# Semaphore declarations and the output-store ring of the sorted-experts phase

A Trainium2 kernel in raw Bass, reviewed for correctness before it was run.

## The reference

~~~python
import numpy as np
import jax
import jax.numpy as jnp
def _softmax(x, axis=-1):
    return jax.nn.softmax(x, axis=axis)
def _gelu(x):
    return jax.nn.gelu(x, approximate=True)
def _silu(x):
    return jax.nn.silu(x)
def _sigmoid(x):
    return jax.nn.sigmoid(x)
def _layernorm(x, axis=-1, eps=1e-05):
    m = jnp.mean(x, axis=axis, keepdims=True)
    v = jnp.var(x, axis=axis, keepdims=True)
    return (x - m) / jnp.sqrt(v + eps)
def _scatter_add(tgt, idx, src, axis=0):
    return tgt.at[idx].add(src)
def _segment_sum(src, seg, n):
    return jax.ops.segment_sum(src, seg, n)
kernel_name = 'mk_seq_postln_d2_jaxref_r8_6c1e16'
def setup_inputs(seed: int=0):
    np.random.seed(seed)
    _w = jnp.asarray
    def _L0_attn_setup():
        import jax, jax.numpy as jnp
        import numpy as np
        import math
        D_MODEL = 256
        D_STATE = 16
        EXPAND = 2
        D_INNER = D_MODEL * EXPAND
        DT_RANK = math.ceil(D_MODEL / 16)
        BATCH, SEQ_LEN = (2, 64)
        key = jax.random.key(seed)
        ks = jax.random.split(key, 6)
        x = jax.random.normal(ks[0], (BATCH, SEQ_LEN, D_INNER), dtype=jnp.float32)
        A_log = jnp.log(jax.random.uniform(ks[1], (D_INNER, D_STATE), minval=0.5, maxval=16.0, dtype=jnp.float32))
        D = jnp.ones((D_INNER,), dtype=jnp.float32)
        x_proj_w = 0.02 * jax.random.normal(ks[2], (DT_RANK + 2 * D_STATE, D_INNER), dtype=jnp.float32)
        dt_init_std = DT_RANK ** (-0.5)
        dt_proj_w = jax.random.uniform(ks[3], (D_INNER, DT_RANK), minval=-dt_init_std, maxval=dt_init_std, dtype=jnp.float32)
        dt = jnp.exp(jax.random.uniform(ks[4], (D_INNER,), dtype=jnp.float32) * (math.log(0.1) - math.log(0.001)) + math.log(0.001))
        dt = jnp.clip(dt, 0.0001, None)
        dt_proj_b = dt + jnp.log(-jnp.expm1(-dt))
        return {'x': x, 'A_log': A_log, 'D': D, 'x_proj_w': x_proj_w, 'dt_proj_w': dt_proj_w, 'dt_proj_b': dt_proj_b}
    _L0_attn_in = _L0_attn_setup()
    def _L0_ffn_setup():
        import jax, jax.numpy as jnp
        import numpy as np
        DIM = 512
        INTER = 128
        E = 16
        GROUPS = 4
        LIM = 2
        K = 2
        SHARED_INTER = 2 * INTER
        SCALE = 1.0
        key = jax.random.key(seed)
        ks = jax.random.split(key, 16)
        def n(k, shape, s=0.02):
            return jax.random.normal(k, shape, jnp.float32) * s
        return {'x': jax.random.normal(ks[0], (1, 256, DIM), jnp.float32), 'router_w': n(ks[1], (DIM, E)), 'router_b': n(ks[2], (E,)), 'router_bias': n(ks[3], (E,), 1.0), 'ew1': n(ks[4], (E, DIM, INTER)), 'eb1': n(ks[5], (E, INTER)), 'ew2': n(ks[6], (E, DIM, INTER)), 'eb2': n(ks[7], (E, INTER)), 'ew3': n(ks[8], (E, INTER, DIM)), 'eb3': n(ks[9], (E, DIM)), 'sw1': n(ks[10], (DIM, SHARED_INTER)), 'sb1': n(ks[11], (SHARED_INTER,)), 'sw2': n(ks[12], (DIM, SHARED_INTER)), 'sb2': n(ks[13], (SHARED_INTER,)), 'sw3': n(ks[14], (SHARED_INTER, DIM)), 'sb3': n(ks[15], (DIM,))}
    _L0_ffn_in = _L0_ffn_setup()
    def _L1_attn_setup():
        import jax, jax.numpy as jnp
        import numpy as np
        HIDDEN = 512
        HEADS = 32
        D_K = HIDDEN // HEADS
        key = jax.random.key(seed)
        ks = jax.random.split(key, 5)
        scale = 1.0 / np.sqrt(HIDDEN)
        x = jax.random.normal(ks[0], (2, 256, HIDDEN), dtype=jnp.float32)
        w_q = jax.random.uniform(ks[1], (HIDDEN, HIDDEN), jnp.float32, -scale, scale)
        w_k = jax.random.uniform(ks[2], (HIDDEN, HIDDEN), jnp.float32, -scale, scale)
        w_v = jax.random.uniform(ks[3], (HIDDEN, HIDDEN), jnp.float32, -scale, scale)
        w_o = jax.random.uniform(ks[4], (HIDDEN, HIDDEN), jnp.float32, -scale, scale)
        return {'x': x, 'w_q': w_q, 'w_k': w_k, 'w_v': w_v, 'w_o': w_o}
    _L1_attn_in = _L1_attn_setup()
    def _L1_ffn_setup():
        import jax, jax.numpy as jnp
        import numpy as np
        BS = 128
        FP8_MAX = 448.0
        def act_quant(x):
            T, K = x.shape
            xb = x.reshape(T, K // BS, BS)
            amax = jnp.max(jnp.abs(xb), axis=-1)
            scale = amax / FP8_MAX + 1e-12
            xq = (xb / scale[:, :, None]).reshape(T, K)
            return (xq, scale)
        def linear_dsv3(x, wq, w_scale):
            T, K = x.shape
            N = wq.shape[0]
            xq, xs = act_quant(x)
            xdq = (xq.reshape(T, K // BS, BS) * xs[:, :, None]).reshape(T, K)
            wdq = (wq.reshape(N // BS, BS, K // BS, BS) * w_scale[:, None, :, None]).reshape(N, K)
            return xdq @ wdq.T
        key = jax.random.key(seed)
        ks = jax.random.split(key, 4)
        DIM, INTER = (512, 1792)
        def make_qweight(k, n, m):
            w = jax.random.normal(k, (n, m), dtype=jnp.float32) * 0.02
            wb = w.reshape(n // BS, BS, m // BS, BS)
            amax = jnp.max(jnp.abs(wb), axis=(1, 3))
            scale = amax / FP8_MAX + 1e-12
            wq = (wb / scale[:, None, :, None]).reshape(n, m)
            return (wq, scale)
        x = jax.random.normal(ks[0], (2, 128, DIM), dtype=jnp.float32)
        w1, w1_scale = make_qweight(ks[1], INTER, DIM)
        w3, w3_scale = make_qweight(ks[2], INTER, DIM)
        w2, w2_scale = make_qweight(ks[3], DIM, INTER)
        return {'x': x, 'w1': w1, 'w1_scale': w1_scale, 'w3': w3, 'w3_scale': w3_scale, 'w2': w2, 'w2_scale': w2_scale}
    _L1_ffn_in = _L1_ffn_setup()
    _d = {'L0_attn_x': _L0_attn_in['x'], 'L0_attn_A_log': _L0_attn_in['A_log'], 'L0_attn_D': _L0_attn_in['D'], 'L0_attn_x_proj_w': _L0_attn_in['x_proj_w'], 'L0_attn_dt_proj_w': _L0_attn_in['dt_proj_w'], 'L0_attn_dt_proj_b': _L0_attn_in['dt_proj_b'], 'L0_ffn_router_w': _L0_ffn_in['router_w'], 'L0_ffn_router_b': _L0_ffn_in['router_b'], 'L0_ffn_router_bias': _L0_ffn_in['router_bias'], 'L0_ffn_ew1': _L0_ffn_in['ew1'], 'L0_ffn_eb1': _L0_ffn_in['eb1'], 'L0_ffn_ew2': _L0_ffn_in['ew2'], 'L0_ffn_eb2': _L0_ffn_in['eb2'], 'L0_ffn_ew3': _L0_ffn_in['ew3'], 'L0_ffn_eb3': _L0_ffn_in['eb3'], 'L0_ffn_sw1': _L0_ffn_in['sw1'], 'L0_ffn_sb1': _L0_ffn_in['sb1'], 'L0_ffn_sw2': _L0_ffn_in['sw2'], 'L0_ffn_sb2': _L0_ffn_in['sb2'], 'L0_ffn_sw3': _L0_ffn_in['sw3'], 'L0_ffn_sb3': _L0_ffn_in['sb3'], 'L1_attn_w_q': _L1_attn_in['w_q'], 'L1_attn_w_k': _L1_attn_in['w_k'], 'L1_attn_w_v': _L1_attn_in['w_v'], 'L1_attn_w_o': _L1_attn_in['w_o'], 'L1_ffn_w1': _L1_ffn_in['w1'], 'L1_ffn_w1_scale': _L1_ffn_in['w1_scale'], 'L1_ffn_w3': _L1_ffn_in['w3'], 'L1_ffn_w3_scale': _L1_ffn_in['w3_scale'], 'L1_ffn_w2': _L1_ffn_in['w2'], 'L1_ffn_w2_scale': _L1_ffn_in['w2_scale']}
    _x0 = _d['L0_attn_x']
    _d['L0_attn_x'] = jax.random.normal(jax.random.fold_in(jax.random.key(seed), 1), (4, 512, 512), dtype=_x0.dtype)
    del _x0
    return _d
def reference(L0_attn_x, L0_attn_A_log, L0_attn_D, L0_attn_x_proj_w, L0_attn_dt_proj_w, L0_attn_dt_proj_b, L0_ffn_router_w, L0_ffn_router_b, L0_ffn_router_bias, L0_ffn_ew1, L0_ffn_eb1, L0_ffn_ew2, L0_ffn_eb2, L0_ffn_ew3, L0_ffn_eb3, L0_ffn_sw1, L0_ffn_sb1, L0_ffn_sw2, L0_ffn_sb2, L0_ffn_sw3, L0_ffn_sb3, L1_attn_w_q, L1_attn_w_k, L1_attn_w_v, L1_attn_w_o, L1_ffn_w1, L1_ffn_w1_scale, L1_ffn_w3, L1_ffn_w3_scale, L1_ffn_w2, L1_ffn_w2_scale):
    def _L0_attn_ref(x, A_log, D, x_proj_w, dt_proj_w, dt_proj_b):
        import jax, jax.numpy as jnp
        import numpy as np
        import math
        D_MODEL = 256
        D_STATE = 16
        EXPAND = 2
        D_INNER = D_MODEL * EXPAND
        DT_RANK = math.ceil(D_MODEL / 16)
        BATCH, SEQ_LEN = (2, 64)
        A = -jnp.exp(A_log)
        xp = jnp.einsum('bld,rd->blr', x, x_proj_w)
        dt_in = xp[..., :DT_RANK]
        B = xp[..., DT_RANK:DT_RANK + D_STATE]
        C = xp[..., DT_RANK + D_STATE:]
        dt = jax.nn.softplus(jnp.einsum('blr,dr->bld', dt_in, dt_proj_w) + dt_proj_b)
        dA = jnp.exp(dt[..., None] * A)
        dBx = dt[..., None] * B[:, :, None, :] * x[..., None]
        def step(h, inp):
            dA_t, dBx_t, C_t = inp
            h = dA_t * h + dBx_t
            y = jnp.einsum('bdn,bn->bd', h, C_t)
            return (h, y)
        h0 = jnp.zeros((x.shape[0], D_INNER, D_STATE), dtype=x.dtype)
        _, ys = jax.lax.scan(step, h0, (jnp.moveaxis(dA, 1, 0), jnp.moveaxis(dBx, 1, 0), jnp.moveaxis(C, 1, 0)))
        y = jnp.moveaxis(ys, 0, 1) + D * x
        return y
    def _L0_ffn_ref(x, router_w, router_b, router_bias, ew1, eb1, ew2, eb2, ew3, eb3, sw1, sb1, sw2, sb2, sw3, sb3):
        import jax, jax.numpy as jnp
        import numpy as np
        DIM = 512
        INTER = 128
        E = 16
        GROUPS = 4
        LIM = 2
        K = 2
        SHARED_INTER = 2 * INTER
        SCALE = 1.0
        shape = x.shape
        xt = x.reshape(-1, DIM)
        T = xt.shape[0]
        logits = xt @ router_w + router_b
        scores = jax.nn.softmax(logits.astype(jnp.float32), axis=-1) + router_bias
        g = scores.reshape(T, GROUPS, E // GROUPS)
        _, gidx = jax.lax.top_k(g.max(axis=-1), LIM)
        keep = jnp.zeros((T, GROUPS), bool).at[jnp.arange(T)[:, None], gidx].set(True)
        masked = jnp.where(keep[:, :, None], g, -jnp.inf).reshape(T, E)
        _, idx = jax.lax.top_k(masked, K)
        vals = (jnp.take_along_axis(scores, idx, axis=1) * SCALE).astype(x.dtype)
        gate = jnp.zeros((T, E), x.dtype).at[jnp.arange(T)[:, None], idx].add(vals)
        def step(y, p):
            w1, b1, w2, b2, w3, b3, ge = p
            h = jax.nn.silu(xt @ w1 + b1) * (xt @ w2 + b2)
            return (y + ge[:, None] * (h @ w3 + b3), None)
        y, _ = jax.lax.scan(step, jnp.zeros_like(xt), (ew1, eb1, ew2, eb2, ew3, eb3, gate.T))
        z = jax.nn.silu(xt @ sw1 + sb1) * (xt @ sw2 + sb2) @ sw3 + sb3
        return (y + z).reshape(shape)
    def _L1_attn_ref(x, w_q, w_k, w_v, w_o):
        import jax, jax.numpy as jnp
        import numpy as np
        HIDDEN = 512
        HEADS = 32
        D_K = HIDDEN // HEADS
        B, S, _ = x.shape
        def proj(w):
            y = jnp.einsum('bsd,ed->bse', x, w)
            return y.reshape(B, S, HEADS, D_K).transpose(0, 2, 1, 3)
        q, k, v = (proj(w_q), proj(w_k), proj(w_v))
        scores = jnp.einsum('bhqd,bhkd->bhqk', q, k) / jnp.sqrt(jnp.float32(D_K))
        attn = jax.nn.softmax(scores, axis=-1)
        out = jnp.einsum('bhqk,bhkd->bhqd', attn, v)
        out = out.transpose(0, 2, 1, 3).reshape(B, S, HIDDEN)
        return jnp.einsum('bse,oe->bso', out, w_o)
    def _L1_ffn_ref(x, w1, w1_scale, w3, w3_scale, w2, w2_scale):
        import jax, jax.numpy as jnp
        import numpy as np
        BS = 128
        FP8_MAX = 448.0
        def act_quant(x):
            T, K = x.shape
            xb = x.reshape(T, K // BS, BS)
            amax = jnp.max(jnp.abs(xb), axis=-1)
            scale = amax / FP8_MAX + 1e-12
            xq = (xb / scale[:, :, None]).reshape(T, K)
            return (xq, scale)
        def linear_dsv3(x, wq, w_scale):
            T, K = x.shape
            N = wq.shape[0]
            xq, xs = act_quant(x)
            xdq = (xq.reshape(T, K // BS, BS) * xs[:, :, None]).reshape(T, K)
            wdq = (wq.reshape(N // BS, BS, K // BS, BS) * w_scale[:, None, :, None]).reshape(N, K)
            return xdq @ wdq.T
        B, S, D = x.shape
        xf = x.reshape(-1, D)
        g = linear_dsv3(xf, w1, w1_scale)
        u = linear_dsv3(xf, w3, w3_scale)
        h = jax.nn.silu(g) * u
        y = linear_dsv3(h, w2, w2_scale)
        return y.reshape(B, S, D)
    x = L0_attn_x
    x = _layernorm(x + _L0_attn_ref(x, L0_attn_A_log, L0_attn_D, L0_attn_x_proj_w, L0_attn_dt_proj_w, L0_attn_dt_proj_b), axis=-1)
    x = _layernorm(x + _L0_ffn_ref(x, L0_ffn_router_w, L0_ffn_router_b, L0_ffn_router_bias, L0_ffn_ew1, L0_ffn_eb1, L0_ffn_ew2, L0_ffn_eb2, L0_ffn_ew3, L0_ffn_eb3, L0_ffn_sw1, L0_ffn_sb1, L0_ffn_sw2, L0_ffn_sb2, L0_ffn_sw3, L0_ffn_sb3), axis=-1)
    x = _layernorm(x + _L1_attn_ref(x, L1_attn_w_q, L1_attn_w_k, L1_attn_w_v, L1_attn_w_o), axis=-1)
    x = _layernorm(x + _L1_ffn_ref(x, L1_ffn_w1, L1_ffn_w1_scale, L1_ffn_w3, L1_ffn_w3_scale, L1_ffn_w2, L1_ffn_w2_scale), axis=-1)
    return x
_drawn_inputs = setup_inputs
def setup_inputs(seed=0):
    import zlib
    import numpy as np
    out = dict(_drawn_inputs(seed))
    spreads = {'L0_attn_D': (1.0, 0.2)}
    factors = {'L0_attn_A_log': 18.99,
     'L0_attn_dt_proj_w': 35.809,
     'L0_attn_dt_proj_b': 14.301,
     'L0_ffn_router_w': 8.0,
     'L0_ffn_router_b': 22.232,
     'L0_ffn_eb1': 8.0,
     'L0_ffn_eb2': 8.0,
     'L0_ffn_sb1': 8.0,
     'L0_ffn_sb2': 8.0,
     'L0_ffn_sb3': 2.707,
     'L1_attn_w_q': 6.918,
     'L1_attn_w_k': 6.24,
     'L1_ffn_w1_scale': 6.955,
     'L1_ffn_w3_scale': 6.82,
     'L1_ffn_w2_scale': 8.0,
     'L0_attn_x_proj_w': 4.026}
    for name, (base, spread) in spreads.items():
        noise = np.random.default_rng([zlib.crc32(name.encode()), seed]).standard_normal(out[name].shape)
        drawn = base * np.exp(spread * noise) if base else spread * noise
        out[name] = jnp.asarray(drawn.astype(out[name].dtype))
    for name, factor in factors.items():
        out[name] = (out[name] * factor).astype(out[name].dtype)
    return out
~~~

## The kernel before

This version passed the check below.

Parts that the change does not touch are left out, as marked.

~~~python
from contextlib import ExitStack
import concourse.bass as bass
from concourse import mybir
F32 = mybir.dt.float32
F32R = mybir.dt.float32r
ALU = mybir.AluOpType
ACT = mybir.ActivationFunctionType
AX = mybir.AxisListType
P = 128
BATCH, SEQ, DIM = 4, 512, 512
TOK = BATCH * SEQ
KC = DIM // P
TILES = TOK // P
NB = 512
BLOCKS = TOK // NB
PER_BLOCK = NB // P
STATE, RANK = 16, 16
EXPERTS, GROUPS, INTER = 16, 4, 128
MLPS = EXPERTS + 2
TOP = 2
TURN = 4
SORTED = -(-(TOP * TILES + EXPERTS - 1) // TURN) * TURN
WUP = 2 * KC * INTER
WN = WUP + DIM
HEADS, DK = 32, 16
GHEADS = P // DK
UNITS = BATCH * KC
VPAD = 32
FFN_INTER = 1792
FBLOCKS = FFN_INTER // P
FPAIRS = FBLOCKS // 2
EPS = 1e-5
FP8_MAX = 448.0
BIG = 3.0e38
# ... lines 35 to 58 left out
def scoped(nc, ctx, tag, reused=False):
# ... lines 60 to 62 left out
    def sb(name, shape, dt=F32):
        return ctx.enter_context(nc.sbuf_tensor(f"{tag}_{name}", shape, dt))
    def ps(name, shape):
        return ctx.enter_context(nc.psum_tensor(f"{tag}_{name}", shape, F32))
    def sem(name):
        sems.append(ctx.enter_context(nc.semaphore(f"{tag}_{name}")))
# ... lines 69 to 77 left out
def ssm_inputs(nc, a, g):
    with ExitStack() as ctx:
# ... lines 80 to 101 left out
        ln_ready, dt_ready, b_stored = sem("ln_ready"), sem("dt_ready"), [sem("b_stored0"), sem("b_stored1")]
        u_ready, zeroed, cleared = sem("u_ready"), sem("zeroed"), sem("cleared")
        zero = sb("zero", [P, DIM])
        CLEARS = SORTED // BATCH
# ... lines 106 to 200 left out
        def _(pool):
            nc.gpsimd.memset(zero[:], 0.0).then_inc(zeroed, 1)
            nc.gpsimd.memset(g.sel[:], 0.0).then_inc(u_ready, 1)
            nc.gpsimd.memset(g.ident[:], 0.0).then_inc(u_ready, 1)
            pool.wait_ge(u_ready, 2)
            nc.gpsimd.affine_select(out=g.sel[:], in_=g.sel[:], compare_op=ALU.not_equal, fill=1.0, base=0,
                                    pattern=[[-1, STATE], [0, P]], channel_multiplier=1).then_inc(u_ready, 1)
            nc.gpsimd.affine_select(out=g.ident[:], in_=g.ident[:], compare_op=ALU.not_equal, fill=1.0, base=0,
                                    pattern=[[-1, P]], channel_multiplier=1).then_inc(u_ready, 1)
            for i in range(BATCH * KC):
                b, c = i // KC, i % KC
                pool.wait_ge(dt_ready, i + 1)
                pool.wait_ge(x_in[b], 16)
                cols = slice(b * NB, (b + 1) * NB)
                nc.gpsimd.tensor_tensor(g.U[:, c, cols], g.DT[:, c, cols], g.XT[:, c, cols], ALU.mult).then_inc(u_ready, 1)
def ssm_scan(nc, a, g):
    with ExitStack() as ctx:
        sb, ps, sem = scoped(nc, ctx, "scan", reused=True)
        RING = 4
        STEPS = STATE * KC
# ... lines 221 to 228 left out
        dbx_ready, dbx_0 = sem("dbx_ready"), STATE
        h_ready, h_0 = sem("h_ready"), RING
        hc_ready, hc_0 = sem("hc_ready"), 2 * KC
        y_used_hc, y_used_0 = sem("y_used_hc"), 2
# ... lines 233 to 242 left out
        def _(pool):
            pool.sem_inc(dbx_ready, dbx_0)
            with pool.Fori(0, BATCH) as b:
                for n in range(STATE):
                    pool.wait_ge(b_in[n % RING], b * (16 * STATE // RING) + 16 * (n // RING + 1))
                    for c in range(KC):
                        i = n * KC + c
                        wait_apart(pool, h_ready, b * STEPS + i - RING + 1 + h_0)
                        nc.gpsimd.tensor_tensor(dbx[:, i % RING, :], g.U[:, c, bass.ts(b, NB)], bbc[:, n % RING, :],
                                                ALU.mult).then_inc(dbx_ready, 1)
        @block.scalar
        def _(act):
            with act.Fori(0, BATCH) as b:
                for n in range(STATE):
                    for c in range(KC):
                        i = n * KC + c
                        wait_apart(act, h_ready, b * STEPS + i - 1 + h_0)
                        nc.scalar.activation(da[:, i % 2, :], g.DT[:, c, bass.ts(b, NB)], ACT.Exp,
                                             scale=g.A[:, c, n:n + 1]).then_inc(da_ready, 1)
        @block.vector
        def _(dve):
            dve.sem_inc(h_ready, h_0)
            dve.sem_inc(hc_ready, hc_0)
            dve.sem_inc(y_read, KC)
            def weigh(b, i):
                dve.wait_ge(h_ready, b * STEPS + i + 1 + h_0)
                dve.wait_ge(c_ready, b * STATE + i // KC + 1)
                dve.wait_ge(y_used_hc, b * STEPS + i - 1 + y_used_0)
                nc.vector.tensor_tensor(hc[:, i % 2, :], cbc[:, (i // KC) % 2, :], h[:, i % 2, :],
                                        ALU.mult).then_inc(hc_ready, 1)
            with dve.Fori(0, BATCH) as b:
                for i in range(STEPS):
# ... lines 275 to 277 left out
                    nc.vector.tensor_tensor_scan(h[:, i % 2, :], da[:, i % 2, :], dbx[:, i % RING, :], 0.0,
                                                 ALU.mult, ALU.add).then_inc(h_ready, 1)
                    if i:
                        weigh(b, i - 1)
# ... lines 282 to 288 left out
        def _(pe):
            pe.sem_inc(y_used_hc, y_used_0)
            with pe.Fori(0, BATCH) as b:
                for n in range(STATE + 1):
# ... lines 293 to 306 left out
def normalise(nc, g, tag, by_feature, out=None, quantise=False, gather=False):
    with ExitStack() as ctx:
# ... lines 309 to 322 left out
        if gather:
            GRING = 4
            rows = sb("rows", [P, GRING, TOP, DIM])
            gathered, added = [sem(f"gathered{k}") for k in range(GRING)], sem("added")
        if out is None:
            x_turned, hi_ready, lo_ready = sem("x_turned"), sem("hi_ready"), sem("lo_ready")
        else:
            stored = sem("stored")
        var_ready, std_ready, eps_ready = sem("var_ready"), sem("std_ready"), sem("eps_ready")
        if quantise:
            xq_ready, y_copied = sem("xq_ready"), sem("y_copied")
        block = ctx.enter_context(nc.Block())
        if gather:
# ... lines 336 to 345 left out
        def _(pe):
            for t in range(TILES + 1):
                if by_feature and t < TILES:
                    if t >= 2:
                        pe.wait_ge(x_ready, t - 1)
                    for c in range(KC):
                        mm = pe.transpose(pr[t % 2][:, c * P:(c + 1) * P], g.XT[:, c, t * P:(t + 1) * P], g.ident[:])
                    mm.then_inc(turned, 1)
                if t and out is None:
                    m = t - 1
                    pe.wait_ge(xq_ready if quantise else x_ready, m + 1)
                    if m >= 2:
                        pe.wait_ge(lo_ready, m - 1)
                    for c in range(KC):
                        cols = slice(c * P, (c + 1) * P)
                        mm = pe.transpose(pt[m % 2][:, c, :], xq[:, m % 2, cols] if quantise else g.X[:, m, cols],
                                          g.ident[:])
                    mm.then_inc(x_turned, 1)
        @block.vector
        def _(dve):
# ... lines 366 to 372 left out
            def quantised(m):
# ... lines 374 to 381 left out
                if m >= 2:
                    dve.wait_ge(x_turned, m - 1)
                for c in range(KC):
                    cols = slice(c * P, (c + 1) * P)
# ... lines 386 to 392 left out
            for t in range(TILES + 2):
# ... lines 394 to 406 left out
                if 1 <= t <= TILES:
# ... lines 408 to 413 left out
                    if quantise:
                        quantised(m)
                if t >= 2 and out is None:
                    low_part(t - 2)
        @block.scalar
        def _(act):
            act.wait_ge(eps_ready, 1)
            for t in range(TILES + 2):
                if t < TILES:
                    act.wait_ge(var_ready, t + 1)
                    nc.scalar.activation(std[:, t:t + 1], mv[:, t, 1:2], ACT.Sqrt, bias=eps[:, 0:1]).then_inc(std_ready, 1)
                if quantise and 1 <= t <= TILES:
                    act.wait_ge(x_ready, t)
                    nc.scalar.activation(g.Y[:, t - 1, :], g.X[:, t - 1, :], ACT.Copy).then_inc(y_copied, 1)
                if t >= 2 and out is None:
                    m = t - 2
                    act.wait_ge(x_turned, m + 1)
                    nc.scalar.activation(g.XH[:, :, m * P:(m + 1) * P], pt[m % 2][:], ACT.Copy).then_inc(hi_ready, 1)
        @block.sync
        def _(sp):
            if out is not None:
                rows = out.rearrange("(t p) d -> p t d", p=P)
                for t in range(0, TILES, 2):
# ... lines 437 to 439 left out
def route(nc, a, g):
    with ExitStack() as ctx:
# ... lines 442 to 457 left out
        upper, ones = sb("upper", [P, P]), sb("ones", [P, P])
        steps, before, tile_no = sb("steps", [P, TILES]), sb("before", [P, EXPERTS, EXPERTS]), sb("tile_no", [P, SORTED])
        count, held, start, end = (sb(n, [P, EXPERTS]) for n in ("count", "held", "start", "end"))
        over, early = sb("over", [P, EXPERTS, TILES]), sb("early", [P, EXPERTS, EXPERTS])
        past, owner = sb("past", [1, SORTED, EXPERTS]), sb("owner", [1, SORTED])
        place, chosen = sb("place", full), sb("chosen", full)
        at = sb("at", [P, TOP, TILES])
# ... lines 465 to 469 left out
        loaded, logits, exped, gated = sem("loaded"), sem("logits"), sem("exped"), sem("gated")
        turned, copied, y_ready, y_added = sem("turned"), sem("copied"), sem("y_ready"), sem("y_added")
        dve_chain, split = sem("dve_chain"), sem("split")
        block = ctx.enter_context(nc.Block())
# ... lines 474 to 498 left out
        def _(pe):
            pe.wait_ge(split, 2)
            for t in range(TILES):
                cols = slice(t * P, (t + 1) * P)
                for c in range(KC):
                    for x in (g.XH, g.XL):
                        for w in (rh, rl):
                            first = c == 0 and x is g.XH and w is rh
                            last = c == KC - 1 and x is g.XL and w is rl
                            mm = pe.matmul(pl[:, t, :], x[:, c, cols], w[:, c, :], start=first, stop=last)
            mm.then_inc(logits, 1)
# ... lines 510 to 527 left out
            for t in range(TILES):
                pe.wait_ge(copied, t // PER_BLOCK + 1)
                if t >= 2:
                    pe.wait_ge(y_added, t - 1)
                pe.matmul(py[t % 2][:], gT[:, t * P:(t + 1) * P], b3[:], start=True, stop=True).then_inc(y_ready, 1)
        @block.scalar
        def _(act):
# ... lines 535 to 540 left out
        def _(dve):
# ... lines 542 to 605 left out
            do(nc.vector.tensor_copy(g.at[:], at[:]))
            do(nc.vector.tensor_tensor(past[:], end[0:1].unsqueeze(1).to_broadcast([1, SORTED, EXPERTS]),
                                       tile_no[0:1].unsqueeze(2).to_broadcast([1, SORTED, EXPERTS]), ALU.is_le))
            do(nc.vector.tensor_reduce(owner[:], past[:], AX.X, ALU.add))
            do(nc.vector.tensor_scalar(g.owner[:], owner[:], EXPERTS - 1.0, None, ALU.min))
            for t in range(TILES):
                dve.wait_ge(y_ready, t + 1)
                nc.vector.tensor_tensor(g.Y[:, t, :], py[t % 2][:], g.X[:, t, :], ALU.add).then_inc(y_added, 1)
def shared_mlp(nc, a, g):
    with ExitStack() as ctx:
# ... lines 616 to 623 left out
        scattered = sem("scattered")
        g_ready, u_ready, s_ready, hh_ready = sem("g_ready"), sem("u_ready"), sem("s_ready"), sem("hh_ready")
        h_ready, hl_ready, y_ready, y_added = sem("h_ready"), sem("hl_ready"), sem("y_ready"), sem("y_added")
        STEPS = 2 * BLOCKS
        block = ctx.enter_context(nc.Block())
# ... lines 629 to 636 left out
        def _(pe):
            def up(q):
# ... lines 639 to 641 left out
                if q >= 2:
                    pe.wait_ge(h_ready, q - 1)
                for out, at, ready in ((pg, 0, g_ready), (pu, KC * INTER, u_ready)):
                    for c in range(KC):
                        w = slice(at + c * INTER, at + (c + 1) * INTER)
# ... lines 647 to 649 left out
            def down(q):
                e = q // BLOCKS
                pe.wait_ge(hl_ready, q + 1)
                for j in range(PER_BLOCK):
                    cols = slice(j * P, (j + 1) * P)
                    if q:
                        pe.wait_ge(y_added, PER_BLOCK * (q - 1) + j + 1)
                    three(pe, py[j][:], hh[:, q % 2, cols], hl[:, q % 2, cols], g.wh[e][:, WUP:], g.wl[e][:, WUP:],
                          True, True).then_inc(y_ready, 1)
            for q in range(STEPS):
                up(q)
# ... lines 661 to 664 left out
        def _(act):
            for q in range(STEPS):
                act.wait_ge(g_ready, q + 1)
                if q >= 2:
                    act.wait_ge(h_ready, q - 1)
                nc.scalar.activation(silu[:, q % 2, :], pg[q % 2][:], ACT.Silu,
                                     bias=g.raw[q // BLOCKS][:, WN:WN + 1]).then_inc(s_ready, 1)
                act.wait_ge(h_ready, q + 1)
                if q >= 2:
                    act.wait_ge(y_ready, PER_BLOCK * (q - 1))
                nc.scalar.activation(hh[:, q % 2, :], h[:, q % 2, :], ACT.Copy).then_inc(hh_ready, 1)
        @block.vector
        def _(dve):
            def hidden(q):
                dve.wait_ge(u_ready, q + 1)
                dve.wait_ge(s_ready, q + 1)
                if q >= 2:
                    dve.wait_ge(hl_ready, q - 1)
                nc.vector.scalar_tensor_tensor(out=h[:, q % 2, :], in0=pu[q % 2][:], scalar=g.raw[q // BLOCKS][:, WN + 1:WN + 2],
                                               in1=silu[:, q % 2, :], op0=ALU.add, op1=ALU.mult).then_inc(h_ready, 1)
                dve.wait_ge(hh_ready, q + 1)
                nc.vector.tensor_tensor(hl[:, q % 2, :], h[:, q % 2, :], hh[:, q % 2, :].bitcast(F32),
                                        ALU.subtract).then_inc(hl_ready, 1)
            def add(q):
                for j in range(PER_BLOCK):
                    t = PER_BLOCK * (q % BLOCKS) + j
                    dve.wait_ge(y_ready, PER_BLOCK * q + j + 1)
                    if q >= BLOCKS:
                        dve.wait_ge(y_added, PER_BLOCK * (q - BLOCKS) + j + 1)
                    nc.vector.tensor_tensor(g.Y[:, t, :], py[j][:], g.Y[:, t, :], ALU.add).then_inc(y_added, 1)
            for q in range(STEPS):
                hidden(q)
                if q:
                    add(q - 1)
            add(STEPS - 1)
def sorted_experts(nc, a, g):
    with ExitStack() as ctx:
        sb, ps, sem = scoped(nc, ctx, "exp")
        raw = g.raw + [sb(f"raw{k}", [P, WN + 2]) for k in range(2, TURN)]
        x = [sb(f"x{k}", [P, DIM]) for k in range(TURN)]
        xh = [sb(f"xh{k}", [P, KC, P], F32R) for k in range(2)]
        xl = [sb(f"xl{k}", [P, KC, P], F32R) for k in range(2)]
        silu, h = ([sb(f"{n}{k}", [P, P]) for k in range(2)] for n in ("silu", "h"))
        hh, hl = ([sb(f"{n}{k}", [P, P], F32R) for k in range(2)] for n in ("hh", "hl"))
        y = [sb(f"y{k}", [P, DIM]) for k in range(2)]
        pt = [ps(f"pt{k}", [P, KC, P]) for k in range(2)]
        pgu = [[ps(f"p{n}{k}", [P, NB]) for n in "gu"] for k in range(2)]
        py = [ps(f"py{k}", [P, DIM]) for k in range(2)]
        x_in, w_in = [sem(f"x_in{k}") for k in range(TURN)], [sem(f"w_in{k}") for k in range(TURN)]
        y_stored = [sem(f"y_stored{k}") for k in range(2)]
        up_hi, down_hi = sem("up_hi"), sem("down_hi")
        up_lo, down_lo = sem("up_lo"), sem("down_lo")
        x_turned, xh_ready, xl_ready = sem("x_turned"), sem("xh_ready"), sem("xl_ready")
        g_ready, u_ready, s_ready, h_ready = sem("g_ready"), sem("u_ready"), sem("s_ready"), sem("h_ready")
        hh_ready, hl_ready, y_ready, y_copied = sem("hh_ready"), sem("hl_ready"), sem("y_ready"), sem("y_copied")
        AHEAD = TURN
        block = ctx.enter_context(nc.Block())
        def steps(eng, stages):
            for n in range(TURN):
                for lag, do in stages:
                    if n >= lag:
                        do(n - lag, n - lag)
            with eng.Fori(1, SORTED // TURN) as i:
                for n in range(TURN):
                    for lag, do in stages:
                        do(i * TURN + (n - lag), (n - lag) % TURN)
            for n in range(max(lag for lag, _ in stages)):
                for lag, do in stages:
                    if n < lag:
                        do(SORTED + n - lag, (n - lag) % TURN)
        @block.sync
        def _(sp):
            def load_x(j, s):
                sp.wait_ge(x_turned, j - TURN + 1 + AHEAD)
                sp.dma_start(x[s][:].unsqueeze(1), g.sorted_x.rearrange("(t p) d -> p t d", p=P)[:, bass.ds(j, 1), :]
                             ).then_inc(x_in[s], 16)
            def load_w(j, s):
                sp.wait_ge(up_lo, j - TURN + 1 + AHEAD)
                sp.wait_ge(down_lo, j - TURN + 1 + AHEAD)
                sp.wait_ge(h_ready, j - TURN + 1 + AHEAD)
                e = nc.values_load(g.owner[0:1, bass.ds(j, 1)], engines=(mybir.EngineType.SP,), min_val=0,
                                   max_val=EXPERTS - 1)
                sp.dma_start(raw[s][:].unsqueeze(1), a["w123"][bass.ds(e, 1)].rearrange("e p w -> p e w")
                             ).then_inc(w_in[s], 16)
            def store_y(j, s):
                sp.wait_ge(y_copied, j + 1 + AHEAD)
                sp.dma_start(g.sorted_y.rearrange("(t p) d -> p t d", p=P)[:, bass.ds(j, 1), :], y[s % 2][:].unsqueeze(1)
                             ).then_inc(y_stored[s % 2], 16)
            steps(sp, [(0, load_x), (0, load_w), (TURN, store_y)])
            for k in range(2):
                sp.wait_ge(y_stored[k], 16 * SORTED // 2)
        @block.gpsimd
        def _(pool):
            pool.sem_inc(down_lo, AHEAD)
            def up_weights_hi(j, s):
                pool.wait_ge(w_in[s], (j - s) * (16 // TURN) + 16)
                wait_apart(pool, u_ready, j - 1 + AHEAD)
                nc.gpsimd.tensor_scalar(g.wh[s % 2][:, 0:WUP], raw[s][:, 0:WUP], 1.0, 0.0, ALU.mult,
                                        ALU.add).then_inc(up_hi, 1)
            def down_weights_lo(j, s):
                pool.wait_ge(down_hi, j + 1)
                wait_apart(pool, y_ready, j - 1 + AHEAD)
                nc.gpsimd.tensor_tensor(g.wl[s % 2][:, WUP:WN], raw[s][:, WUP:WN], g.wh[s % 2][:, WUP:WN].bitcast(F32),
                                        ALU.subtract).then_inc(down_lo, 1)
            steps(pool, [(0, up_weights_hi), (1, down_weights_lo)])
        @block.tensor
        def _(pe):
            pe.sem_inc(x_turned, AHEAD)
            pe.sem_inc(u_ready, AHEAD)
            pe.sem_inc(y_ready, AHEAD)
            def turn(j, s):
                pe.wait_ge(x_in[s], (j - s) * (16 // TURN) + 16)
                pe.wait_ge(xl_ready, j - 1 + AHEAD)
                for c in range(KC):
                    mm = pe.transpose(pt[s % 2][:, c, :], x[s][:, c * P:(c + 1) * P], g.ident[:])
                mm.then_inc(x_turned, 1)
            def up(j, s):
                k = s % 2
                pe.wait_ge(xl_ready, j + 1 + AHEAD)
                pe.wait_ge(up_lo, j + 1 + AHEAD)
                pe.wait_ge(h_ready, j - 1 + AHEAD)
                for n, ready in ((0, g_ready), (1, u_ready)):
                    for c in range(KC):
                        w = slice((n * KC + c) * INTER, (n * KC + c + 1) * INTER)
                        mm = three(pe, pgu[k][n][:, 0:P], g.wh[k][:, w], g.wl[k][:, w], xh[k][:, c, :], xl[k][:, c, :],
                                   c == 0, c == KC - 1)
                    mm.then_inc(ready, 1)
            def down(j, s):
                k = s % 2
                pe.wait_ge(hl_ready, j + 1)
                pe.wait_ge(down_lo, j + 1 + AHEAD)
                pe.wait_ge(y_copied, j - 1 + AHEAD)
                three(pe, py[k][:], hh[k][:], hl[k][:], g.wh[k][:, WUP:WN], g.wl[k][:, WUP:WN], True,
                      True).then_inc(y_ready, 1)
            steps(pe, [(0, turn), (1, up), (2, down)])
        @block.scalar
        def _(act):
            act.sem_inc(y_copied, AHEAD)
            def y_copy(j, s):
                act.wait_ge(y_ready, j + 1 + AHEAD)
                if not (isinstance(j, int) and j < 2):
                    wait_apart(act, y_stored[s % 2], (j - s % 2) * 8)
                nc.scalar.activation(y[s % 2][:], py[s % 2][:], ACT.Copy).then_inc(y_copied, 1)
            def x_hi(j, s):
                act.wait_ge(x_turned, j + 1 + AHEAD)
                act.wait_ge(u_ready, j - 1 + AHEAD)
                nc.scalar.activation(xh[s % 2][:], pt[s % 2][:], ACT.Copy).then_inc(xh_ready, 1)
            def down_weights_hi(j, s):
                act.wait_ge(w_in[s], (j - s) * (16 // TURN) + 16)
                act.wait_ge(y_ready, j - 1 + AHEAD)
                nc.scalar.activation(g.wh[s % 2][:, WUP:WN], raw[s][:, WUP:WN], ACT.Copy).then_inc(down_hi, 1)
            def gate(j, s):
                act.wait_ge(g_ready, j + 1)
                act.wait_ge(h_ready, j - 1 + AHEAD)
                nc.scalar.activation(silu[s % 2][:], pgu[s % 2][0][:, 0:P], ACT.Silu,
                                     bias=raw[s][:, WN:WN + 1]).then_inc(s_ready, 1)
            def h_hi(j, s):
                act.wait_ge(h_ready, j + 1 + AHEAD)
                act.wait_ge(y_ready, j - 1 + AHEAD)
                nc.scalar.activation(hh[s % 2][:], h[s % 2][:], ACT.Copy).then_inc(hh_ready, 1)
            steps(act, [(3, y_copy), (0, x_hi), (1, down_weights_hi), (1, gate), (1, h_hi)])
        @block.vector
        def _(dve):
            dve.sem_inc(xl_ready, AHEAD)
            dve.sem_inc(up_lo, AHEAD)
            dve.sem_inc(h_ready, AHEAD)
            def x_lo(j, s):
                dve.wait_ge(xh_ready, j + 1)
                nc.vector.tensor_tensor(xl[s % 2][:], pt[s % 2][:], xh[s % 2][:].bitcast(F32),
                                        ALU.subtract).then_inc(xl_ready, 1)
            def up_weights_lo(j, s):
                dve.wait_ge(up_hi, j + 1)
                nc.vector.tensor_tensor(g.wl[s % 2][:, 0:WUP], raw[s][:, 0:WUP], g.wh[s % 2][:, 0:WUP].bitcast(F32),
                                        ALU.subtract).then_inc(up_lo, 1)
            def hidden(j, s):
                dve.wait_ge(u_ready, j + 1 + AHEAD)
                dve.wait_ge(s_ready, j + 1)
                nc.vector.scalar_tensor_tensor(out=h[s % 2][:], in0=pgu[s % 2][1][:, 0:P], scalar=raw[s][:, WN + 1:WN + 2],
                                               in1=silu[s % 2][:], op0=ALU.add, op1=ALU.mult).then_inc(h_ready, 1)
            def h_lo(j, s):
                dve.wait_ge(hh_ready, j + 1)
                nc.vector.tensor_tensor(hl[s % 2][:], h[s % 2][:], hh[s % 2][:].bitcast(F32),
                                        ALU.subtract).then_inc(hl_ready, 1)
            steps(dve, [(0, x_lo), (0, up_weights_lo), (1, hidden), (1, h_lo)])
def project(nc, a, g):
    with ExitStack() as ctx:
        sb, ps, sem = scoped(nc, ctx, "proj")
# ... lines 852 to 862 left out
        QK = 2 * KC * BLOCKS
# ... lines 864 to 943 left out
def attend(nc, a, g):
    with ExitStack() as ctx:
        sb, ps, sem = scoped(nc, ctx, "att")
        SET = 4
        SETS = HEADS // SET
        RING = 4
        STEPS = 4
        LEAD = 7
        PER_B = SETS * STEPS
        MROW = 96
# ... lines 954 to 999 left out
        def _(sp):
# ... lines 1001 to 1004 left out
            def batch(b, last):
                for s in range(SETS):
                    if not (last and s + 3 >= SETS):
                        load(sp, b, s + 3)
                    if not (last and s + 1 >= SETS):
                        load_max(sp, b, s + 1)
            with sp.Fori(0, BATCH - 1) as b:
# ... lines 1012 to 1024 left out
        def _(pe):
            pe.sem_inc(pv_done, pv_0)
            pe.sem_inc(turned_m, turned_0)
            pe.sem_inc(o_turned, o_turned_0)
            def first(b, step, item):
                w, n = step // STEPS, (step % STEPS) * 4 + item
                head, qt = n // 4, n % 4
                if n == 0:
                    if isinstance(b, int) and b == 0 and w < RING:
                        pe.wait_ge(q_pads, w + 1)
                        pe.wait_ge(k_pads, 3 * w + 3)
# ... lines 1036 to 1040 left out
            def turn_max(b, w):
                pe.wait_ge(max_done, 4 * PER_B * b + 4 * STEPS * (w + 1) + max_0)
                if not (isinstance(b, int) and b == 0 and w == 0):
                    pe.wait_ge(o_done, SETS * b + w - 2 + o_done_0)
                for qt in range(4):
                    mm = pe.transpose(p_turn[0:SET, qt * P:(qt + 1) * P], top[w % 2][:, qt, :], g.ident[:])
                mm.then_inc(turned_m, 1)
            def second(b, step, pair):
                s, kt = step // STEPS, step % STEPS
                if kt == 0 and pair == 0:
                    pe.wait_ge(m_in[s % RING], 32 * (SETS // RING) * b + 32 * (s // RING + 1))
                pe.wait_ge(exp_done, 2 * (PER_B * b + step - 1) + pair + 1 + exp_0)
# ... lines 1053 to 1080 left out
            def batch(b, begin, last):
                for step in range(PER_B):
                    ahead = not (last and step + LEAD >= PER_B)
                    s, kt = step // STEPS, step % STEPS
                    second(b, step, 0)
# ... lines 1086 to 1088 left out
                    if ahead:
                        first(b, step + LEAD, 1)
                    if not (begin and step == 0):
                        weigh(b, step - 1)
                    if ahead:
                        first(b, step + LEAD, 2)
                        first(b, step + LEAD, 3)
                    maxima = not (last and s + 1 >= SETS)
                    if kt == 1 and maxima:
                        turn_max(b, s + 1)
                    if kt == 2 and not (begin and s == 0):
                        turn_out(b, s - 1, maxima)
            batch(0, True, False)
# ... lines 1102 to 1107 left out
        def _(act):
            act.sem_inc(exp_done, exp_0)
            act.sem_inc(o_copied, copied_0)
            def exps(b, step, pair):
                act.wait_ge(second_ready, 2 * (PER_B * b + step) + pair + 1)
# ... lines 1113 to 1124 left out
            def batch(b, begin, last):
                for step in range(PER_B):
                    s, kt = step // STEPS, step % STEPS
                    exps(b, step, 0)
                    if kt == 2 and not (last and s + 1 >= SETS):
                        high_max(b, s + 1)
                    exps(b, step, 1)
                    if kt == 0 and not (begin and s == 0):
                        copy_out(b, s - 1)
            batch(0, True, False)
# ... lines 1135 to 1139 left out
        def _(dve):
            dve.sem_inc(max_done, max_0)
            dve.sem_inc(o_done, o_done_0)
            for k in range(RING):
                nc.vector.memset(qs[k][64:P, :, :].bitcast(F32), 0.0).then_inc(q_pads, 1)
# ... lines 1145 to 1173 left out
            def batch(b, begin, last):
                for step in range(PER_B):
                    s, kt = step // STEPS, step % STEPS
                    ahead = not (last and step + LEAD >= PER_B)
                    for item in range(4):
                        if ahead:
                            maximum(b, step + LEAD, item)
                        if item == 1 and kt == 2 and not (last and s + 1 >= SETS):
                            low_max(b, s + 1)
                        if item == 1 and kt == 3 and not (begin and s == 0):
                            divide(b, s - 1)
            batch(0, True, False)
# ... lines 1186 to 1250 left out
def quantised_mlp(nc, a, g):
    with ExitStack() as ctx:
        sb, ps, sem = scoped(nc, ctx, "ffn")
        PAIR = 2 * P
        W13 = KC * 2 * PAIR
        WN = W13 + 2 * DIM
# ... lines 1257 to 1271 left out
        w_in, sc_in, pool_chain, dve_chain = sem("w_in"), sem("sc_in"), sem("pool_chain"), sem("dve_chain")
        g_ready, s_ready, hh_ready = sem("g_ready"), sem("s_ready"), sem("hh_ready")
        split_ready, split_0 = sem("split_ready"), 1
        u_used, used_0 = sem("u_used"), 2
        turned, turned_0 = sem("turned"), 2
        hq_ready, hq_0 = sem("hq_ready"), 2
        hl_ready, hl_0 = sem("hl_ready"), 2
        y_ready, y_0 = sem("y_ready"), 2 * TILES
        y_added, added_0 = sem("y_added"), TILES
        block = ctx.enter_context(nc.Block())
# ... lines 1282 to 1294 left out
        def _(pool):
            pool.sem_inc(split_ready, split_0)
            pool.wait_ge(sc_in, 16)
            def split(p, s):
# ... lines 1299 to 1302 left out
                pool.wait_ge(pool_chain, 2 * p + 1)
                wait_apart(pool, y_ready, (p - 1) * TILES + y_0)
                nc.gpsimd.tensor_scalar(wh[s][:], raw[:], 1.0, 0.0, ALU.mult, ALU.add).then_inc(pool_chain, 1)
                pool.wait_ge(pool_chain, 2 * p + 2)
# ... lines 1307 to 1309 left out
        def _(pe):
            pe.sem_inc(y_ready, y_0)
            pe.sem_inc(turned, turned_0)
            def pair(p, s):
                def up(t):
                    pe.wait_ge(u_used, TILES * p + t - 1 + used_0)
                    for c in range(KC):
                        w = slice(c * 2 * PAIR, (c + 1) * 2 * PAIR)
                        cols = slice(t * P, (t + 1) * P)
                        mm = three(pe, pg[t % 2][:], g.XH[:, c, cols], g.XL[:, c, cols], wh[s][:, w], wl[s][:, w],
                                   c == 0, c == KC - 1)
                    mm.then_inc(g_ready, 1)
                def turn(t):
                    pe.wait_ge(hq_ready, TILES * p + t + 1 + hq_0)
                    pe.wait_ge(hl_ready, TILES * p + t - 1 + hl_0)
                    for i in range(2):
                        mm = pe.transpose(pt[t % 2][:, i, :], hq[:, t % 2, i * P:(i + 1) * P], g.ident[:])
                    mm.then_inc(turned, 1)
                def down(t):
                    pe.wait_ge(hl_ready, TILES * p + t + 1 + hl_0)
                    pe.wait_ge(y_added, TILES * p + t - 1 + added_0)
                    for i in range(2):
                        w = slice(W13 + i * DIM, W13 + (i + 1) * DIM)
                        mm = three(pe, py[t % 2][:], hh[:, t % 2, i, :], hl[:, t % 2, i, :], wh[s][:, w], wl[s][:, w],
                                   i == 0, i == 1)
                    mm.then_inc(y_ready, 1)
                pe.wait_ge(split_ready, p + 1 + split_0)
                for t in range(TILES + 2):
# ... lines 1338 to 1345 left out
        def _(act):
            def pair(p, s):
                for t in range(TILES + 1):
                    if t < TILES:
                        act.wait_ge(g_ready, TILES * p + t + 1)
                        act.wait_ge(u_used, TILES * p + t - 1 + used_0)
                        nc.scalar.activation(silu[:, t % 2, :], pg[t % 2][:, 0:PAIR], ACT.Silu).then_inc(s_ready, 1)
                    if t:
                        m = t - 1
                        act.wait_ge(turned, TILES * p + m + 1 + turned_0)
                        act.wait_ge(y_ready, TILES * p + m - 1 + y_0)
                        nc.scalar.activation(hh[:, m % 2], pt[m % 2][:], ACT.Copy).then_inc(hh_ready, 1)
            pairs(act, pair)
        @block.vector
        def _(dve):
            own = Chain(dve, dve_chain)
            dve.sem_inc(u_used, used_0)
            dve.sem_inc(hq_ready, hq_0)
            dve.sem_inc(hl_ready, hl_0)
            dve.sem_inc(y_added, added_0)
            PER_TILE = 4
            def pair(p, s):
                def hidden(t):
                    n = TILES * p + t
                    own.base, own.n = PER_TILE * n, 0
                    dve.wait_ge(s_ready, n + 1)
                    dve.wait_ge(hq_ready, n + hq_0)
                    nc.vector.tensor_tensor(h[:], pg[t % 2][:, PAIR:2 * PAIR], silu[:, t % 2, :],
# ... lines 1374 to 1387 left out
                def low(t):
                    dve.wait_ge(hh_ready, TILES * p + t + 1)
                    nc.vector.tensor_tensor(hl[:, t % 2], pt[t % 2][:], hh[:, t % 2].bitcast(F32),
                                            ALU.subtract).then_inc(hl_ready, 1)
                def add(t):
                    dve.wait_ge(y_ready, TILES * p + t + 1 + y_0)
                    dve.wait_ge(y_added, TILES * (p - 1) + t + 1 + added_0)
                    nc.vector.tensor_tensor(g.Y[:, t, :], py[t % 2][:], g.Y[:, t, :], ALU.add).then_inc(y_added, 1)
# ... lines 1396 to 1405 left out
def program(nc, a, out):
    g = Shared()
    g.brow_dram = nc.dram_tensor("brow_dram", [STATE, BATCH, NB], F32, kind="Internal").ap()
    g.qk_dram = nc.dram_tensor("qk_dram", [2, 2, UNITS, P, NB], F32, kind="Internal").ap()
    g.v_dram = nc.dram_tensor("v_dram", [TILES, P, HEADS * VPAD], F32, kind="Internal").ap()
    g.sorted_x = nc.dram_tensor("sorted_x", [SORTED * P, DIM], F32, kind="Internal").ap()
    g.sorted_y = nc.dram_tensor("sorted_y", [SORTED * P, DIM], F32, kind="Internal").ap()
# ... lines 1413 to 1503 left out
def kernel(**inputs):
# ... lines 1505 to 1509 left out
    aps = {n: nc.dram_tensor(f"in_{n}", v.shape, mybir.dt.from_np(v.dtype), kind="ExternalInput").ap()
           for n, v in arrays.items()}
    out = nc.dram_tensor("out_x", (TOK, DIM), F32, kind="ExternalOutput").ap()
# ... lines 1513 to 1516 left out
~~~

## The change

The sorted-experts pipeline already gives most of its ring semaphores a head start, so that the first trips need no special case. This version gives the two store semaphores `y_stored` the same treatment: SP raises each by 16 before its steps, and every wait on them counts from 16. `y_copy` on the Scalar engine then loses its test for the first tile. The declarations are regrouped so that semaphores without a head start come first and those with one follow.

~~~diff
--- before.py
+++ after.py
@@ -710,14 +710,13 @@
         pt = [ps(f"pt{k}", [P, KC, P]) for k in range(2)]
         pgu = [[ps(f"p{n}{k}", [P, NB]) for n in "gu"] for k in range(2)]
         py = [ps(f"py{k}", [P, DIM]) for k in range(2)]
         x_in, w_in = [sem(f"x_in{k}") for k in range(TURN)], [sem(f"w_in{k}") for k in range(TURN)]
+        up_hi, down_hi, xh_ready, g_ready = sem("up_hi"), sem("down_hi"), sem("xh_ready"), sem("g_ready")
+        s_ready, hh_ready, hl_ready = sem("s_ready"), sem("hh_ready"), sem("hl_ready")
         y_stored = [sem(f"y_stored{k}") for k in range(2)]
-        up_hi, down_hi = sem("up_hi"), sem("down_hi")
-        up_lo, down_lo = sem("up_lo"), sem("down_lo")
-        x_turned, xh_ready, xl_ready = sem("x_turned"), sem("xh_ready"), sem("xl_ready")
-        g_ready, u_ready, s_ready, h_ready = sem("g_ready"), sem("u_ready"), sem("s_ready"), sem("h_ready")
-        hh_ready, hl_ready, y_ready, y_copied = sem("hh_ready"), sem("hl_ready"), sem("y_ready"), sem("y_copied")
+        x_turned, xl_ready, u_ready, h_ready = sem("x_turned"), sem("xl_ready"), sem("u_ready"), sem("h_ready")
+        up_lo, down_lo, y_ready, y_copied = sem("up_lo"), sem("down_lo"), sem("y_ready"), sem("y_copied")
         AHEAD = TURN
         block = ctx.enter_context(nc.Block())
         def steps(eng, stages):
             for n in range(TURN):
@@ -749,11 +748,13 @@
             def store_y(j, s):
                 sp.wait_ge(y_copied, j + 1 + AHEAD)
                 sp.dma_start(g.sorted_y.rearrange("(t p) d -> p t d", p=P)[:, bass.ds(j, 1), :], y[s % 2][:].unsqueeze(1)
                              ).then_inc(y_stored[s % 2], 16)
+            for k in range(2):
+                sp.sem_inc(y_stored[k], 16)
             steps(sp, [(0, load_x), (0, load_w), (TURN, store_y)])
             for k in range(2):
-                sp.wait_ge(y_stored[k], 16 * SORTED // 2)
+                sp.wait_ge(y_stored[k], 16 * SORTED // 2 + 16)
         @block.gpsimd
         def _(pool):
             pool.sem_inc(down_lo, AHEAD)
             def up_weights_hi(j, s):
@@ -801,10 +802,9 @@
         def _(act):
             act.sem_inc(y_copied, AHEAD)
             def y_copy(j, s):
                 act.wait_ge(y_ready, j + 1 + AHEAD)
-                if not (isinstance(j, int) and j < 2):
-                    wait_apart(act, y_stored[s % 2], (j - s % 2) * 8)
+                wait_apart(act, y_stored[s % 2], (j - s % 2) * 8 + 16)
                 nc.scalar.activation(y[s % 2][:], py[s % 2][:], ACT.Copy).then_inc(y_copied, 1)
             def x_hi(j, s):
                 act.wait_ge(x_turned, j + 1 + AHEAD)
                 act.wait_ge(u_ready, j - 1 + AHEAD)
~~~

## The check

The check is the build for the chip, then a run in the instruction-level simulator with its race detector on. The run must end, and the outputs must be finite and agree with the reference within bounds. The ways it can end:

A. it passes
B. a data race: two accesses to the same memory (SBUF, PSUM or DRAM) that nothing orders, a PSUM bank conflict among them
C. a semaphore race: a wait that different increments can meet, or an increment or clear that is not ordered with a wait and can change what the wait sees
D. deadlock or hang: instructions wait on each other for ever, whether the build finds the cycle, the simulator stops, or the run times out
E. NaN or inf turns up in an output or on the way
F. wrong values: finite, but they differ from the reference by more than the check allows
G. a read of memory that was never written or still holds another tile's data, or an access out of bounds
H. the build refuses the kernel: no space, an operand or instruction that the hardware rules do not allow, or a check of the builder such as low-precision accumulation
I. the chip stops the program with an error

## The review, before the run

**Store ring `y[0..1]`.** This is the place with real risk. The Scalar engine writes `y[s % 2]` in `y_copy`, and SP's `store_y` reads it by DMA. Before `y_copy(j)`, the earlier stores from the same slot number `(j - s % 2) / 2`, each adding 16. The wait must therefore be `(j - s % 2) * 8` plus the head start of 16, and the code has `(j - s % 2) * 8 + 16`.
- j = 0 (peeled, n = 3, lag 3): waits for 16, met by SP's `sem_inc`.
- j = 1 (loop, i = 1, n = 0, s = 1): `(1 - 1) * 8 + 16 = 16`, met by the head start of `y_stored[1]`.
- j = 2 (i = 1, n = 1, s = 2): 32, so store 0 has landed.
- j = 47 (epilogue, n = 2, s = 3): `46 * 8 + 16 = 384`, which is the head start plus the 23 stores of tiles 1 to 45.

The old test skipped only j = 0, because j = 1 is already a loop expression. Every other wait moves by exactly 16.

**Final count.** SORTED is 47 rounded up to 48, so each slot has 24 stores. The total is 24 * 16 + 16 = 400, and SP waits for `16 * SORTED // 2 + 16` = 400. No store is left in flight at the end.

**Two sources on one semaphore.** `y_stored[k]` is now raised by SP itself and by SP's DMAs. This place deserves the least trust. The Trainium skill's DMA page advises a dedicated semaphore that is zero at first DMA use, and here it holds 16.

In order terms it closes. `sp.sem_inc(y_stored[k], 16)` precedes `steps(sp, ...)` in SP's own program, and the first store is issued only at i = 1, n = 0. Store 0 also waits on `y_copied`, which follows `y_copy(0)`, so it cannot help to meet the wait for 16.

For each later wait, the next store to that slot is issued only after the `y_copy` being held. The value at the wait is therefore exactly the head start plus completed stores, and partial increments of one DMA cannot stand in for another. All values are multiples of 16. What remains is a possible tool rule against mixing the two sources; no code shown states one.

**Cross-engine head start.** SP raises the semaphore and the Scalar engine waits on it. The same shape already passes: `dve.sem_inc(xl_ready, AHEAD)` meets the PE wait in `turn(0)`. The amount is not new either, since `pool.sem_inc(dbx_ready, dbx_0)` also adds 16.

**Deadlock.** SP raises both semaphores before any wait of its own. `y_copy(j)` needs `store_y(j - 2)`, which SP reaches at step j + 2 after `load_w(j + 2)`. That load needs `up_lo`, `down_lo` and `h_ready` only up to tile j - 2, which do not depend on `y_copy(j)`. The graph is as before, plus two edges from SP's first instructions.

**Declarations.** The old list has 8 + 2 + 15 = 25 semaphores and the new one has the same 25. Each tuple has matching names and `sem(...)` strings: 4, 3, 4 and 4. No name is lost. Physical numbers may be permuted. Clearing is in left-out lines, but four engines already raise semaphores at the start of this block, so the handover between scopes must already tolerate early increments.

**Dynamic wait value.** Adding a constant to a loop expression matches `j + 1 + AHEAD` elsewhere. `wait_apart` already takes plain integers, as in `wait_apart(pool, u_ready, j - 1 + AHEAD)` in the peeled steps.

**Safe because untouched.** PSUM tiles `pt`, `pgu` and `py`, weight buffers, start and stop flags, dtypes, the DRAM views and `values_load` bounds are unchanged. Values stored are the same, so numerics and initialisation do not move.

Chances: A 0.80, B 0.03, C 0.08, D 0.03, E 0.01, F 0.01, G 0.01, H 0.02, I 0.01.

Forecast: A.

## The result

The version passed the check.

## Which parts matter

Each of these was run through the same check:

- the change without its part at lines 714 to 719 (from `y_stored = [sem(f"y_stored{k}") for k in range(2)]`) of the kernel before: passed the check
- the change without its part at lines 753 to 755 (from `steps(sp, [(0, load_x), (0, load_w), (TURN, store_y)])`) of the kernel before: deadlocked ("DeadlockException: Deadlock detected! / simulate(): machine quiescent with 7 timeline(s) still parked — deadlock: /   core 0 I-16863: parked on SemWait { wait: SyncWait { sync_type: semaphore, id: 187, ant_name: Some("exp_y_copied"), wait_mode: sem_ge_reg, wait_value: None, wait_reg: Some("SP_tmp_4352") }, receive_overhead_ns: 0 }")
- the change without its part at lines 805 to 806 (from `if not (isinstance(j, int) and j < 2):`) of the kernel before: failed with a data race ("RaceCondition: Single-core race (core 0) / WRITE(exp_y0) without proper synchronization with prior op READ(exp_y0) that updates exp_y_stored0 to 32, but this WRITE only waited on exp_y_stored0 >= 0. The prior op is SDMA packets on HWDGE queue of SP (qSPDynamicHW) engines 0,1,2,3,4,5,6,7,8,9,10,11,12,13,14,15 (#101 on engine 0). / Prior Instruction I-4391 :  SP DMACopy out=[dt.float32@sorted_y_set:R[SP_tmp_4389][[512, 128], [1, 512]], R64[SP_bcreg1_lo:SP_bcreg1_hi]] in=[dt.float32@exp_y0_set:[[512, 128], [1, 512]], R64[SP_bcreg1_lo:SP_bcreg1_hi]] queue=qS")

## Why

**What the head start must satisfy.** `y_stored[k]` now starts at 16 through `sp.sem_inc(y_stored[k], 16)`. Everything that waits on it must therefore count from 16. There are two such waits, one in `y_copy` on the Scalar engine and one at the end of SP's block.

**The wait in `y_copy`.** The Scalar engine overwrites `y[s % 2]`, which an earlier `store_y` may still be reading. Before `y_copy(j)`, `(j - s % 2) / 2` stores from that slot must have landed, each worth 16. With the head start, the right value is `(j - s % 2) * 8 + 16`, which is what the line says.
- Tile 0 (peeled, n = 3, lag 3) and tile 1 (i = 1, n = 0, s = 1) wait for 16, which SP's increment alone provides.
- Tile 2 (i = 1, n = 1, s = 2) waits for 32, which needs store 0.
- Tile 47 (last steps, n = 2, s = 3) waits for 384, which is 16 plus the 23 stores of tiles 1 to 45 in that slot.

**The wait cannot be met early.** `store_y(j)` waits for `y_copied` at `j + 1 + AHEAD`, so it follows `y_copy(j)`. `y_copy(j)` in turn waits for the previous store of its slot. At most one store per semaphore is in flight, so a partial count of a later DMA cannot stand in for an earlier one.

**The run with the old wait decides this.** With the head start kept but `y_copy` unchanged, tile 2 waits for `(2 - 0) * 8` = 16, which the head start already meets. The check found a data race on `exp_y0` against a read that "updates exp_y_stored0 to 32". That is store 0, at 16 + 16. The message says the write waited only for `>= 0`, while the printed line gives 16 for tile 2. Why the detector prints 0 is not settled here. Either number is too small.

**The run without the head start decides the other side.** On the Scalar engine, `y_copy(0)` is the first stage of the fourth peeled step and waits for `y_stored[0]` at 16. On SP, `store_y(0)` comes at i = 1, n = 0, after the peeled loads and the loads of tile 4. It waits for `y_copied` at 5, which has only the 4 of `act.sem_inc(y_copied, AHEAD)`. The Scalar engine waits for a store, and the store waits for the copy. The check reported a deadlock with SP parked on `exp_y_copied`, which agrees.

In the full version SP raises both semaphores before any wait of its own, so the first two copies never depend on a store.

**The end of the block.** Each slot gets 24 stores, so it ends at 16 + 24 * 16 = 400. The wait `16 * SORTED // 2 + 16` is 400. Left at 384, it would be met with the last store of each slot still unproved (not run alone).

**The declarations.** The old list and the new one hold the same 25 semaphores with matching names. The version without the regrouping also passed, so that part carries no behaviour the check can see.

**Not settled.** How semaphores are cleared between scopes lies in lines left out. The pass shows that the kernel tolerates this head start, but not by what mechanism.

## On a chip

The Trainium skill's DMA page tells authors to dedicate a semaphore to a DMA and says that it must be zero at its first DMA use. `y_stored` holds 16 when the first store is issued, so the change departs from that rule as written. The simulator accepted this; no run on a chip is shown, so what the departure does for these SP stores stays open, and the pass does not show that it is safe there.

## The review in hindsight

The forecast was right. The deciding step was the count in the store ring: "j = 2 (i = 1, n = 1, s = 2): 32, so store 0 has landed", together with the final total of 400. The run with the old wait raced on `exp_y0` at the store that brings the count to 32, so the count at tile 2, the next copy into that slot, did matter. The note that store 0 "cannot help to meet the wait for 16" is the other half, and the run without the head start deadlocked there.

One sentence was loose. The review said "The value at the wait is therefore exactly the head start plus completed stores". The DMA page says the count can also pass through partial values while a store is in flight. The argument still holds, because `y_copied` and the `y_copy` wait keep at most one store in flight per semaphore and every wait asks for its full count.

## What to carry to other kernels

When a semaphore is given a head start, move the increment and every wait on it by the same amount, the final drain included, and recount the first and last trips of each slot. Here the increment without the wait gave a data race, and the wait without the increment gave a deadlock. For a semaphore raised by DMAs, a head start goes against the DMA page's rule as written, that it must be zero at its first DMA use, and this pass in the simulator does not show that it is safe on a chip. Check also whether more than one transfer per semaphore can be in flight, because an intermediate count does not tell which bytes have landed.
